# Rebalancing the closing layer norms over ScalarE, VectorE and GpSimd, with split output stores

A Trainium2 kernel in raw Bass, reviewed for correctness before it was run.

## The reference

~~~python
import numpy as np
import jax
import jax.numpy as jnp
def _softmax(x, axis=-1):
    return jax.nn.softmax(x, axis=axis)
def _gelu(x):
    return jax.nn.gelu(x, approximate=True)
def _silu(x):
    return jax.nn.silu(x)
def _sigmoid(x):
    return jax.nn.sigmoid(x)
def _layernorm(x, axis=-1, eps=1e-05):
    m = jnp.mean(x, axis=axis, keepdims=True)
    v = jnp.var(x, axis=axis, keepdims=True)
    return (x - m) / jnp.sqrt(v + eps)
def _scatter_add(tgt, idx, src, axis=0):
    return tgt.at[idx].add(src)
def _segment_sum(src, seg, n):
    return jax.ops.segment_sum(src, seg, n)
kernel_name = 'mk_seq_postln_d1_jaxref_r8_83b021'
def setup_inputs(seed: int=0):
    np.random.seed(seed)
    _w = jnp.asarray
    def _L0_attn_setup():
        import jax, jax.numpy as jnp
        import numpy as np
        B, S, D = (4, 256, 128)
        def _xavier(key, shape):
            bound = float(np.sqrt(6.0 / (shape[0] + shape[1])))
            return jax.random.uniform(key, shape, dtype=jnp.float32, minval=-bound, maxval=bound)
        key = jax.random.key(seed)
        k0, k1, k2, k3 = jax.random.split(key, 4)
        return {'embeddings': jax.random.normal(k0, (B, S, D), dtype=jnp.float32), 'W_Q': _xavier(k1, (D, D)), 'W_K': _xavier(k2, (D, D)), 'W_V': _xavier(k3, (D, D))}
    _L0_attn_in = _L0_attn_setup()
    def _L0_ffn_setup():
        import jax, jax.numpy as jnp
        import numpy as np
        TOP_K = 2
        TEMP = 0.9
        EPS = 1e-05
        B, S, D, F, E = (2, 256, 128, 512, 8)
        def _moe_forward(x, gate_w, gate_b, w1, b1, w2, b2, ln_g, ln_b):
            logits = (x @ gate_w + gate_b) / TEMP
            topk_vals, topk_idx = jax.lax.top_k(logits, TOP_K)
            keep = jax.nn.one_hot(topk_idx, E, dtype=jnp.bool_).any(-2)
            masked = jnp.where(keep, logits, -jnp.inf)
            gate_probs = jax.nn.softmax(masked, axis=-1)
            h = jnp.einsum('bsd,edf->bsef', x, w1) + b1
            h = jax.nn.gelu(h, approximate=False)
            expert_out = jnp.einsum('bsef,efd->bsed', h, w2) + b2
            out = jnp.einsum('bse,bsed->bsd', gate_probs, expert_out)
            mu = out.mean(-1, keepdims=True)
            var = out.var(-1, keepdims=True)
            out = (out - mu) / jnp.sqrt(var + EPS) * ln_g + ln_b
            return out
        key = jax.random.key(seed)
        ks = jax.random.split(key, 4)
        scale_in = 1.0 / np.sqrt(D)
        scale_ff = 1.0 / np.sqrt(F)
        return {'x': jax.random.normal(ks[0], (B, S, D), jnp.float32), 'gate_w': jax.random.normal(ks[1], (D, E), jnp.float32) * scale_in, 'gate_b': jnp.zeros((E,), jnp.float32), 'w1': jax.random.normal(ks[2], (E, D, F), jnp.float32) * scale_in, 'b1': jnp.zeros((E, F), jnp.float32), 'w2': jax.random.normal(ks[3], (E, F, D), jnp.float32) * scale_ff, 'b2': jnp.zeros((E, D), jnp.float32), 'ln_g': jnp.ones((D,), jnp.float32), 'ln_b': jnp.zeros((D,), jnp.float32)}
    _L0_ffn_in = _L0_ffn_setup()
    _d = {'L0_attn_embeddings': _L0_attn_in['embeddings'], 'L0_attn_W_Q': _L0_attn_in['W_Q'], 'L0_attn_W_K': _L0_attn_in['W_K'], 'L0_attn_W_V': _L0_attn_in['W_V'], 'L0_ffn_gate_w': _L0_ffn_in['gate_w'], 'L0_ffn_gate_b': _L0_ffn_in['gate_b'], 'L0_ffn_w1': _L0_ffn_in['w1'], 'L0_ffn_b1': _L0_ffn_in['b1'], 'L0_ffn_w2': _L0_ffn_in['w2'], 'L0_ffn_b2': _L0_ffn_in['b2'], 'L0_ffn_ln_g': _L0_ffn_in['ln_g'], 'L0_ffn_ln_b': _L0_ffn_in['ln_b']}
    _x0 = _d['L0_attn_embeddings']
    _d['L0_attn_embeddings'] = jax.random.normal(jax.random.fold_in(jax.random.key(seed), 1), (8, 512, 128), dtype=_x0.dtype)
    del _x0
    return _d
def reference(L0_attn_embeddings, L0_attn_W_Q, L0_attn_W_K, L0_attn_W_V, L0_ffn_gate_w, L0_ffn_gate_b, L0_ffn_w1, L0_ffn_b1, L0_ffn_w2, L0_ffn_b2, L0_ffn_ln_g, L0_ffn_ln_b):
    def _L0_attn_ref(embeddings, W_Q, W_K, W_V):
        import jax, jax.numpy as jnp
        import numpy as np
        B, S, D = (4, 256, 128)
        def _xavier(key, shape):
            bound = float(np.sqrt(6.0 / (shape[0] + shape[1])))
            return jax.random.uniform(key, shape, dtype=jnp.float32, minval=-bound, maxval=bound)
        _, seq_len, d = embeddings.shape
        Q = embeddings @ W_Q
        K = embeddings @ W_K
        V = embeddings @ W_V
        scale = 1.0 / jnp.sqrt(jnp.float32(d))
        scores = jnp.einsum('bqd,bkd->bqk', Q, K) * scale
        causal = jnp.tril(jnp.ones((seq_len, seq_len), dtype=bool))
        scores = jnp.where(causal[None, :, :], scores, -jnp.inf)
        probs = jax.nn.softmax(scores, axis=-1)
        return jnp.einsum('bqk,bkd->bqd', probs, V)
    def _L0_ffn_ref(x, gate_w, gate_b, w1, b1, w2, b2, ln_g, ln_b):
        import jax, jax.numpy as jnp
        import numpy as np
        TOP_K = 2
        TEMP = 0.9
        EPS = 1e-05
        B, S, D, F, E = (2, 256, 128, 512, 8)
        def _moe_forward(x, gate_w, gate_b, w1, b1, w2, b2, ln_g, ln_b):
            logits = (x @ gate_w + gate_b) / TEMP
            topk_vals, topk_idx = jax.lax.top_k(logits, TOP_K)
            keep = jax.nn.one_hot(topk_idx, E, dtype=jnp.bool_).any(-2)
            masked = jnp.where(keep, logits, -jnp.inf)
            gate_probs = jax.nn.softmax(masked, axis=-1)
            h = jnp.einsum('bsd,edf->bsef', x, w1) + b1
            h = jax.nn.gelu(h, approximate=False)
            expert_out = jnp.einsum('bsef,efd->bsed', h, w2) + b2
            out = jnp.einsum('bse,bsed->bsd', gate_probs, expert_out)
            mu = out.mean(-1, keepdims=True)
            var = out.var(-1, keepdims=True)
            out = (out - mu) / jnp.sqrt(var + EPS) * ln_g + ln_b
            return out
        return _moe_forward(x, gate_w, gate_b, w1, b1, w2, b2, ln_g, ln_b)
    x = L0_attn_embeddings
    x = _layernorm(x + _L0_attn_ref(x, L0_attn_W_Q, L0_attn_W_K, L0_attn_W_V), axis=-1)
    x = _layernorm(x + _L0_ffn_ref(x, L0_ffn_gate_w, L0_ffn_gate_b, L0_ffn_w1, L0_ffn_b1, L0_ffn_w2, L0_ffn_b2, L0_ffn_ln_g, L0_ffn_ln_b), axis=-1)
    return x
_drawn_inputs = setup_inputs
def setup_inputs(seed=0):
    import zlib
    import numpy as np
    out = dict(_drawn_inputs(seed))
    spreads = {'L0_ffn_gate_b': (0.0, 0.1),
     'L0_ffn_b1': (0.0, 0.1),
     'L0_ffn_b2': (0.0, 0.1),
     'L0_ffn_ln_g': (1.0, 0.2),
     'L0_ffn_ln_b': (0.0, 0.1)}
    factors = {}
    for name, (base, spread) in spreads.items():
        noise = np.random.default_rng([zlib.crc32(name.encode()), seed]).standard_normal(out[name].shape)
        drawn = base * np.exp(spread * noise) if base else spread * noise
        out[name] = jnp.asarray(drawn.astype(out[name].dtype))
    for name, factor in factors.items():
        out[name] = (out[name] * factor).astype(out[name].dtype)
    return out
~~~

## The kernel before

This version passed the check below.

Parts that the change does not touch are left out, as marked.

~~~python
from contextlib import ExitStack
import concourse.bass as bass
from concourse import mybir
F32 = mybir.dt.float32
F16 = mybir.dt.float16
BF16 = mybir.dt.bfloat16
I32 = mybir.dt.int32
U32 = mybir.dt.uint32
U8 = mybir.dt.uint8
ALU = mybir.AluOpType
ACT = mybir.ActivationFunctionType
AX = mybir.AxisListType
P = 128
GROUPS = (4, 4)
UNROLL = 16
LAG = 2
TEMPERATURE = 0.9
EPS = 1e-5
WSCALE = 64.0
MASKED = -1e30
RSQRT_MAGIC = float(0x5F3759DF)
def moe_block(nc, emb, W_Q, W_K, W_V, gate_w, gate_b, w1, b1, w2, b2, ln_g, ln_b, out):
    B, S, D = emb.shape
    E, _, F = w1.shape
    TB = S // P
    NT = B * TB
    N = NT * P
    FC = F // P
    TOPK = 2
    SCALE = float(D) ** -0.5
# ... lines 31 to 36 left out
    J = sum(group_tiles)
    BODIES = -(-J // UNROLL)
    LAST = J - (BODIES - 1) * UNROLL
    JP = BODIES * UNROLL
    PREFILL = JP // B
    assert JP % B == 0
    SPLIT = group_first[1] // UNROLL
    ROW = D + 2
    GATE, BACK = D, D + 1
    slots = nc.dram_tensor("slots", [JP * P, ROW], F32, kind="Internal").ap()
    returned = nc.dram_tensor("returned", [TOPK * N + JP * P, D], F32, kind="Internal").ap()
    ctx = ExitStack()
    with ctx:
        def sb(name, shape, dt=F32):
            return ctx.enter_context(nc.sbuf_tensor(name, shape, dt))
        def sem(name):
            return ctx.enter_context(nc.semaphore(name))
# ... lines 54 to 71 left out
        OFF = [P * i * (i + 1) // 2 for i in range(TB + 1)]
# ... lines 73 to 96 left out
        NG = max(GROUPS) * TB * TOPK
# ... lines 98 to 106 left out
        HB = 4
# ... lines 108 to 111 left out
        W = 2 * F
        wf = sb("wf", [P, 2, W])
        PART = 2 * W + P
        experts = sb("experts", [P, E * PART], F16)
        BW, LO = F + D, 32
# ... lines 117 to 126 left out
        SETS = [(t0, t0 + n * TB // 2, g) for g, n in enumerate(GROUPS)
                for t0 in (group_b0[g] * TB, group_b0[g] * TB + n * TB // 2)]
        TA = group_b0[1] * TB
        SUM_BODIES = TA // UNROLL
        SUM_FROM = BODIES - 1 - SUM_BODIES
        pair = [rows[:, k, :, 0:D] for k in range(TOPK)]
        sum_stats = sb("sum_stats", [P, NT, 6])
        sum_moments = sb("sum_moments", [P, NT, 2])
        sum_var, sum_tmp = sb("sum_var", [P, NT]), sb("sum_tmp", [P, NT])
        sum_rstd, sum_shift = sb("sum_rstd", [P, NT]), sb("sum_shift", [P, NT])
        bank = [ctx.enter_context(nc.psum_tensor(f"bank{i}", [P, 512], F32)) for i in range(8)]
# ... lines 138 to 140 left out
        def prefix_psum(g):
            return (A1, S01)[g][:, 0:2 * TOPK * GROUPS[g] * TB * E]
        const_ready = sem("const_ready")
        ones_ready = sem("ones_ready")
# ... lines 145 to 161 left out
        halves_ready, x1_kept = sem("halves_ready"), sem("x1_kept")
        rows_copied = [sem(f"rows_copied{g}") for g in range(len(GROUPS))]
        logits_psum, logits_read = sem("logits_psum"), sem("logits_read")
        chosen_ready = sem("chosen_ready")
        route_psum, route_read = sem("route_psum"), sem("route_read")
        egap_ready = sem("egap_ready")
        dispatch_ready, numbers_ready = sem("dispatch_ready"), sem("numbers_ready")
        dispatched = [sem(f"dispatched{g}") for g in range(len(GROUPS))]
        ws_ready = sem("ws_ready")
        wh_ready, wl_ready = sem("wh_ready"), sem("wl_ready")
        bias_loaded, bias_ready = sem("bias_loaded"), sem("bias_ready")
        slot_loaded = [sem(f"slot_loaded{s}") for s in range(HB)]
        meta_loaded = sem("meta_loaded")
        wait_held = sem("wait_held")
        slotT_psum, slotT_ready = sem("slotT_psum"), sem("slotT_ready")
        h_psum, gelu_ready, h_split = sem("h_psum"), sem("gelu_ready"), sem("h_split")
        y_psum, y_low_ready, y_ready = sem("y_psum"), sem("y_low_ready"), sem("y_ready")
        y_returned = [sem(f"y_returned{g}") for g in range(len(GROUPS))]
        pair_loaded = [sem(f"pair_loaded{i}") for i in range(len(SETS))]
        moments_ready = [sem(f"moments_ready{i}") for i in range(len(SETS))]
        normed = [sem(f"normed{i}") for i in range(len(SETS))]
        x1_ready, scaled = sem("x1_ready"), sem("scaled")
        summed = [sem(f"summed{i}") for i in range(len(SETS))]
        res_ready, stored = [sem(f"res_ready{i}") for i in range(len(SETS))], sem("stored")
        NCONST, FIRST_CONST = 14, 7
        UNITS = 3
        UNIT = [(0, 1), (2,), (3,)]
        block = ctx.enter_context(nc.Block())
        emb_t = emb.rearrange("b (t p) d -> b p t d", p=P)
        def halves_of(b):
            return rows[:].bitcast(F16)[:, 0, bass.ds(b * TB, TB), :]
        def load_pair(engine, i, t0, t1):
            for k in range(TOPK):
                engine.dma_start(pair[k][:, t0:t1, :],
                                 returned[k * N + t0 * P:k * N + t1 * P, :].rearrange("(t p) d -> p t d", p=P)).then_inc(pair_loaded[i], 16)
        def wf_chunks(k):
            return wf[:, k, :].rearrange("p (c d) -> p c d", d=P)
        def chunks(e, low):
            return experts[:, bass.ds(e * PART, 2 * W)].rearrange("p (c k d) -> p c k d", k=2, d=P)[:, :, low, :]
        @block.sync
        def _(sp):
            def batch(x, b):
                return x[b] if isinstance(b, int) else x[bass.ds(b, 1)].rearrange("a p t d -> (a p) t d")
            def prefill(b):
                sp.dma_start(slots[bass.ds(b * (PREFILL * P), PREFILL * P), :].rearrange("(j p) w -> p j w", p=P),
                             y[:, bass.ds(b * PREFILL, PREFILL), :]).then_inc(prefilled, 16)
            def keep_x1(b):
                sp.wait_ge(xn_ready, b + 1)
                sp.dma_start(x1[:, bass.ds(b * TB, TB), :], xn[:]).then_inc(x1_kept, 16)
            def copy_rows(b, group):
                tiles = bass.ds(b * TB, TB)
                sp.wait_ge(halves_ready, b + 1)
                sp.dma_start(rows[:, 1, tiles, 0:D], rows[:, 0, tiles, 0:D]).then_inc(rows_copied[group], 16)
            def load_x_in(b):
                sp.wait_ge(xT_psum, b)
                sp.dma_start(x_in[:], batch(emb_t, b)).then_inc(x_in_loaded, 16)
            def load_x_res(b):
                sp.wait_ge(attn_read, b)
                sp.dma_start(x_res[:], batch(emb_t, b)).then_inc(x_res_loaded, 16)
            def load_experts(pair):
                for k in range(2):
                    e = 2 * pair + k
                    if not isinstance(e, int) or e >= 2:
                        sp.wait_ge(wl_ready, e - 1)
                    sp.dma_start(wf[:, k, 0:F], w1[bass.ds(e, 1)].rearrange("a p f -> (a p) f")).then_inc(ew_loaded[k], 16)
# ... lines 227 to 243 left out
            for row, src, n in ((gb, gate_b, E), (lng, ln_g, D), (lnb, ln_b, D)):
                sp.dma_start(row[:], src.rearrange("(a e) -> a e", a=1).broadcast_to([P, n])).then_inc(small_loaded, 16)
            for r in (0, LO):
                sp.dma_start(bias_f[r:r + E, 0:F], b1).then_inc(bias_loaded, 16)
# ... lines 248 to 264 left out
            for b in (B - 2, B - 1):
                keep_x1(b)
                copy_rows(b, 1)
            for g in range(len(GROUPS)):
                sp.wait_ge(dispatched[g], 16 * TOPK * GROUPS[g] * TB)
                i0, i1 = ((0, SPLIT), (SPLIT, BODIES))[g]
                def slot_loads(i, first=False):
                    if not first:
                        sp.wait_ge(meta_loaded, 16 * i)
                    sp.dma_start(slot_meta[:, bass.ds(i * UNROLL, UNROLL), :],
                                 slots[bass.ds(i * (UNROLL * P), UNROLL * P), GATE:ROW]
                                 .rearrange("(j p) w -> p j w", p=P)).then_inc(meta_loaded, 16)
                    first_slot = i * (UNROLL * P) if isinstance(i, int) else sp.snap(i * (UNROLL * P))
                    for s in range(UNROLL):
                        if not first:
                            sp.wait_ge(slotT_psum, i * UNROLL + (s - HB + 1))
                            sp.sem_inc(wait_held, 1)
                        elif s >= HB:
                            sp.wait_ge(slotT_psum, s - HB + 1)
                        if isinstance(i, int) and i == SUM_FROM and s == LAG:
                            sp.wait_ge(y_returned[0], 16 * group_tiles[0])
                            for n, (t0, t1, _) in enumerate(SETS[0:2]):
                                load_pair(sp, n, t0, t1)
                        sp.dma_start(slot_x[:, s % HB, :], slots[bass.ds(first_slot + s * P, P), 0:D]).then_inc(slot_loaded[s % HB], 16)
                if i0 == 0:
                    slot_loads(0, first=True)
                    i0 = 1
                with sp.Fori(i0, min(i1, SUM_FROM)) as i:
                    slot_loads(i)
                for i in range(SUM_FROM, i1):
                    slot_loads(i)
            sp.wait_ge(y_returned[1], 16 * group_tiles[1])
            for i, (t0, t1, g) in enumerate(SETS):
                if g == 1:
                    load_pair(sp, i, t0, t1)
            out_p = out.rearrange("b (t p) d -> p (b t) d", p=P)
            for i, (t0, t1, g) in enumerate(SETS):
                sp.wait_ge(res_ready[i], 1)
                sp.dma_start(out_p[:, t0:t1, :], pair[1][:, t0:t1, :]).then_inc(stored, 16)
            sp.wait_ge(stored, 16 * len(SETS))
        @block.tensor
        def _(pe):
            def transpose_x(b):
                pe.wait_ge(x_in_loaded, (b + 1) * 16)
                if not isinstance(b, int) or b:
                    pe.wait_ge(v_ready, b)
                for t in range(TB):
                    m = nc.tensor.transpose(A0[:, t * P:(t + 1) * P], x_in[:, t, :], ident[:])
                m.then_inc(xT_psum, 1)
            def project_g(b):
                pe.wait_ge(xT_ready, b + 1)
                nc.tensor.matmul(A0[:], mqk[:], xT[:], start=True, stop=True).then_inc(g_psum, 1)
            def project_v(b):
                pe.wait_ge(g_ready, b + 1)
                for t in range(TB):
                    m = nc.tensor.matmul(A0[:, t * P:(t + 1) * P], xT[:, t * P:(t + 1) * P], wv[:], start=True, stop=True)
                m.then_inc(v_psum, 1)
            def scores(b):
                pe.wait_ge(g_ready, b + 1)
                if not isinstance(b, int) or b:
                    pe.wait_ge(probs_ready, b * UNITS)
                for u in range(UNITS):
# ... lines 327 to 330 left out
            def transpose_probs(b, u):
                bk = (T0, T1, T0)[u]
                pe.wait_ge(probs_ready, b * UNITS + (u + 1))
                if u == 2:
                    pe.wait_ge(pT_ready, b * UNITS + 1)
                elif u == 0 and (not isinstance(b, int) or b):
                    pe.wait_ge(pT_ready, b * UNITS)
                o0 = OFF[UNIT[u][0]]
# ... lines 339 to 343 left out
            def weigh_values(b, u):
                pe.wait_ge(pT_ready, b * UNITS + (u + 1))
                if u == 0:
                    pe.wait_ge(v_ready, b + 1)
                    if not isinstance(b, int) or b:
                        pe.wait_ge(attn_read, b)
                for i in UNIT[u]:
# ... lines 351 to 356 left out
            def transpose_xn(b):
                pe.wait_ge(xn_ready, b + 1)
                if not isinstance(b, int) or b:
                    pe.wait_ge(logits_read, b)
                for t in range(TB):
# ... lines 362 to 412 left out
            ROUTE_AT = group_b0[1] + 1
# ... lines 414 to 495 left out
        def _(act):
# ... lines 497 to 530 left out
            def weights_high(e, k):
                act.wait_ge(ws_ready, e + 1)
                nc.scalar.activation(chunks(e, 0), wf_chunks(k), ACT.Copy).then_inc(wh_ready, 1)
            def step(b, first=False, last=False, pair=None, routes=False):
                if not last:
                    copy_xT(b + 1)
                copy_probsT(b, 0)
                copy_probsT(b, 1)
                if not last:
                    copy_g(b + 1)
                if pair is not None:
                    weights_high(2 * pair, 0)
                    weights_high(2 * pair + 1, 1)
                if routes:
                    gate_exp(0)
# ... lines 546 to 561 left out
            act.wait_ge(wT_psum, 1)
            nc.scalar.activation(wqkT[:], A1[:, 0:2 * P], ACT.Copy).then_inc(wT_ready, 1)
            act.wait_ge(m_psum, 1)
            nc.scalar.activation(mqk[:], A1[:, 2 * P:3 * P], ACT.Copy, scale=SCALE).then_inc(m_ready, 1)
            copy_xT(0)
            copy_g(0)
            copy_v(0)
            exponentials(0)
            step(0, first=True)
            ROUTE_AT = group_b0[1] + 1
            step(1, pair=0)
            with act.Fori(2, E // 2 + 1) as b:
                step(b, pair=b - 1)
            step(ROUTE_AT, routes=True)
            with act.Fori(ROUTE_AT + 1, B - 1) as b:
                step(b)
            step(B - 1, last=True)
            normalise_x(B - 1)
            copy_xnT(B - 1)
            gate_exp(1)
            nc.scalar.activation(h[:, 0, 0:1], ones[:, 0:1], ACT.Gelu)
            def normalise(i, second, tiles=None):
                t0, t1, g = SETS[i]
                act.wait_ge(moments_ready[i], second + 1)
                for t in tiles or range(t0, t1):
                    m = nc.scalar.activation(pair[second][:, t, :], pair[0][:, t, :], ACT.Identity,
                                             bias=sum_shift[:, t:t + 1], scale=sum_rstd[:, t:t + 1])
                    if t == t1 - 1:
                        m.then_inc(res_ready[i] if second else normed[i], 1)
            def copy_slots(j, s):
                act.wait_ge(slotT_psum, j + 1)
                nc.scalar.activation(slot_xT[:, s % 2, :], psT[s % 2][:, 0:P].bitcast(F16), ACT.Copy).then_inc(slotT_ready, 1)
            def gelu(j, s):
                act.wait_ge(h_psum, j + 1)
                nc.scalar.activation(h[:, s % 2, :], psH[s % 2][:], ACT.Gelu, scale=1.0 / WSCALE).then_inc(gelu_ready, 1)
            def weigh_low(j, s):
                nc.scalar.activation(y_low[:, s % HB, :], psY[s % HB][:, D:2 * D], ACT.Copy,
                                     scale=slot_meta[:, bass.ds(j, 1), 0:1].rearrange("p a d -> p (a d)")).then_inc(y_low_ready, 1)
            def body(i, first=False, last=False):
                act.wait_ge(meta_loaded, (i + 1) * 16)
                tiles = LAST if last else UNROLL
                for s in range(tiles):
                    if s < tiles - 1 or not last:
                        copy_slots(i * UNROLL + (s + 1), s + 1)
                    gelu(i * UNROLL + s, s)
                    if not first or s >= LAG:
                        weigh_low(i * UNROLL + (s - LAG), (s - LAG) % UNROLL)
                    if last and s >= LAST - 2:
                        t0 = SETS[0][0] + 2 * (s - LAST + 2)
                        normalise(0, 0, range(t0, t0 + 2))
            copy_slots(0, 0)
            body(0, first=True)
            with act.Fori(1, BODIES - 1) as i:
                body(i)
            body(BODIES - 1, last=True)
            for s in range(LAG):
                act.wait_ge(y_psum, J - LAG + s + 1)
                weigh_low(J - LAG + s, (J - LAG + s) % UNROLL)
            normalise(0, 0, range(SETS[0][0] + 4, SETS[0][1]))
            normalise(1, 0)
            normalise(0, 1)
            normalise(2, 0)
            normalise(1, 1)
            normalise(2, 1)
        @block.vector
        def _(dve):
            def maxima(b):
                for u in range(UNITS):
                    dve.wait_ge(scores_psum, b * UNITS + (u + 1))
                    for i in UNIT[u]:
                        m = nc.vector.reduce_max(negmax[:, bass.ds(b * TB + i, 1)], score[i], AX.X, negate=True)
                    m.then_inc(negmax_ready, 1)
            def residual(b):
                dve.wait_ge(attn_psum, b + 1)
                nc.vector.reciprocal(rinv[:], rowsum[:, bass.ds(b * TB, TB)])
                dve.drain()
                dve.wait_ge(x_res_loaded, (b + 1) * 16)
                if not isinstance(b, int) or b:
                    dve.wait_ge(xn_ready, b)
                for t in range(TB):
                    m = nc.vector.scalar_tensor_tensor(out=z[:, t, :], in0=O[:, t * P:(t + 1) * P], scalar=rinv[:, t:t + 1],
                                                       in1=x_res[:, t, :], op0=ALU.mult, op1=ALU.add)
                m.then_inc(attn_read, 1)
            def rsqrt_step(i, r, variance, tmp):
                v = nc.vector
                if i == 0:
                    v.tensor_scalar(r.bitcast(I32), variance.bitcast(I32), -0.5, RSQRT_MAGIC, ALU.mult, ALU.add)
                elif i in (1, 5):
                    v.tensor_tensor(tmp, r, r, ALU.mult)
                elif i == 2:
                    v.tensor_tensor(tmp, tmp, variance, ALU.mult)
                elif i == 3:
                    v.scalar_tensor_tensor(out=tmp, in0=tmp, scalar=-10.0 / 3.0, in1=tmp, op0=ALU.add, op1=ALU.mult)
                elif i == 4:
                    v.scalar_tensor_tensor(out=r, in0=tmp, scalar=5.0, in1=r, op0=ALU.add, op1=ALU.mult)
                elif i == 6:
                    v.scalar_tensor_tensor(out=tmp, in0=tmp, scalar=-0.5 * 0.375 ** 3, in1=variance, op0=ALU.mult, op1=ALU.mult)
                else:
                    v.scalar_tensor_tensor(out=r, in0=tmp, scalar=1.5 * 0.375, in1=r, op0=ALU.add, op1=ALU.mult)
            def norm_and_choose(b, norm=True, choose=True):
                v = nc.vector
                c = b - 1
                ctiles = bass.ds(c * TB, TB)
# ... lines 665 to 668 left out
                if choose:
                    dve.wait_ge(logits_psum, b)
                    v.tensor_tensor(logits[:], A1[:, 0:TB * E].rearrange("p (t e) -> p t e", t=TB),
                                    gb[:].rearrange("p (a e) -> p a e", a=1).broadcast_to([P, TB, E]), ALU.add).then_inc(logits_read, 1)
                dve.drain()
                if norm:
                    for t in range(TB):
# ... lines 676 to 695 left out
                if norm:
# ... lines 697 to 700 left out
                    v.scalar_tensor_tensor(out=shift[:].rearrange("p (t a) -> p t a", a=1), in0=moments[:, :, 0:1], scalar=-1.0,
                                           in1=rstd[:].rearrange("p (t a) -> p t a", a=1), op0=ALU.mult, op1=ALU.mult).then_inc(rstd_ready, 1)
            def low_halves(b):
                dve.wait_ge(high_ready, b + 1)
                x_high, x_low = halves_of(b)[:, :, 0:D], halves_of(b)[:, :, D:2 * D]
                nc.vector.tensor_tensor(x_low, xn[:], x_high, ALU.subtract).then_inc(halves_ready, 1)
            def step(b, first=False, last=False):
                residual(b)
# ... lines 709 to 713 left out
            def split_biases():
                dve.wait_ge(bias_loaded, 64)
                v, low = nc.vector, slice(LO, LO + E)
                v.tensor_scalar(bias_f[low, :], bias_f[low, :], WSCALE, None, ALU.mult).then_inc(bias_ready, 1)
                v.tensor_scalar(bias[0:E, :], bias_f[0:E, :], WSCALE, None, ALU.mult).then_inc(bias_ready, 1)
                dve.wait_ge(bias_ready, 2)
                v.tensor_copy(bias_t[low, :], bias_f[low, :]).then_inc(bias_ready, 1)
                dve.wait_ge(bias_ready, 3)
                v.tensor_tensor(bias[low, :], bias_f[low, :], bias_t[low, :], ALU.subtract).then_inc(bias_ready, 2)
            ROUTE_LINKS = 14
            def assign_link(g, q):
# ... lines 725 to 758 left out
                elif q == 10:
                    v.tensor_copy(rows[:, 0, t0:t0 + n, GATE], gate_p)
                    v.tensor_tensor(rows[:, 1, t0:t0 + n, GATE], gate_p, q_, ALU.mult)
                    v.tensor_scalar(slot_of[:, g, 0:m], slot_f[:, 0:m], float(group_first[g] * P), None,
                                    ALU.add).then_inc(dispatch_ready, 1)
                elif q == 11:
                    v.tensor_tensor(passed[:, 0:nt, :],
# ... lines 766 to 769 left out
                else:
                    v.tensor_scalar(expert_of[:, j0:j0 + nt], passed_n[:, 0:nt], float(E - 1), None, ALU.min).then_inc(numbers_ready, 1)
            nc.vector.memset(running[:, 0, :], 0.0)
            nc.vector.memset(ones[:], 1.0).then_inc(ones_ready, 1)
            dve.wait_ge(ones_ready, 1)
            maxima(0)
            ROUTE_AT = group_b0[1] + 1
# ... lines 777 to 791 left out
            dve.drain()
            def split(i, s, sums=False, chain=None, route=None):
                dve.wait_ge(gelu_ready, i * UNROLL + (s + 1))
                nc.vector.tensor_copy(hh[:, s % HB, :], h[:, s % 2, :])
                if sums:
                    t = (i - SUM_FROM) * UNROLL + s
                    for n, (t0, t1, _) in enumerate(SETS[0:2]):
                        if t == t0:
                            dve.wait_ge(pair_loaded[n], 16 * TOPK)
                    z_, other = (x[:, t, :] for x in pair)
                    nc.vector.tensor_tensor(z_, z_, other, ALU.add)
                if chain is not None:
                    moments_link(chain, 0, TA)
                if route is not None:
                    assign_link(1, route)
                dve.drain()
                nc.vector.tensor_tensor(hl[:, s % HB, :], h[:, s % 2, :], hh[:, s % HB, :], ALU.subtract).then_inc(h_split, 1)
                if sums:
                    nc.vector.bn_stats(sum_stats[:, t, :], z_)
            def weigh(j, s):
                tile = bass.ds(j, 1)
                flat = "p a d -> p (a d)"
                dve.wait_ge(y_low_ready, j + 1)
                nc.vector.scalar_tensor_tensor(out=y[:, tile, 0:D].rearrange(flat), in0=psY[s % HB][:, 0:D],
                                               scalar=slot_meta[:, tile, 0:1].rearrange(flat), in1=y_low[:, s % HB, :],
                                               op0=ALU.mult, op1=ALU.add).then_inc(y_ready, 1)
            def body(i, first=False, last=False, sums=False, chain=None):
                dve.wait_ge(meta_loaded, (i + 1) * 16)
                for s in range(LAST if last else UNROLL):
                    split(i, s, sums, None if chain is None or chain + s >= LINKS else chain + s,
                          2 * s + 1 if first and 2 * s + 1 < ROUTE_LINKS else None)
                    if not first or s >= LAG:
                        weigh(i * UNROLL + (s - LAG), (s - LAG) % UNROLL)
                    if first and 2 * s + 2 < ROUTE_LINKS:
                        assign_link(1, 2 * s + 2)
                        dve.drain()
            LINKS = 12
            def moments_link(q, t0, t1):
                rstd_, var_, tmp_ = sum_rstd[:, t0:t1], sum_var[:, t0:t1], sum_tmp[:, t0:t1]
                one = "p (t a) -> p t a"
                if q < 2:
                    half = (t0 + t1) // 2
                    for t in (range(t0, half), range(half, t1))[q]:
                        nc.vector.bn_aggr(sum_moments[:, t, :], sum_stats[:, t, :])
                elif q == 2:
                    nc.vector.tensor_scalar(var_.rearrange(one, a=1), sum_moments[:, t0:t1, 1:2], EPS, None, ALU.add)
                elif q < LINKS - 1:
                    rsqrt_step(q - 3, rstd_, var_, tmp_)
                else:
                    for i, (u0, u1, g) in enumerate(SETS):
                        if t0 <= u0 and u1 <= t1:
                            nc.vector.scalar_tensor_tensor(out=sum_shift[:, u0:u1].rearrange(one, a=1), in0=sum_moments[:, u0:u1, 0:1],
                                                           scalar=-1.0, in1=sum_rstd[:, u0:u1].rearrange(one, a=1),
                                                           op0=ALU.mult, op1=ALU.mult).then_inc(moments_ready[i], 1)
            body(0, first=True)
            with dve.Fori(1, SUM_FROM) as i:
                body(i)
            for i in range(SUM_FROM, SUM_FROM + SUM_BODIES):
                body(i, sums=True)
            body(BODIES - 1, chain=0, last=True)
            for s in range(LAG):
                weigh(J - LAG + s, (J - LAG + s) % UNROLL)
            def moments_of(t0, t1):
                for t in range(t0, t1):
                    nc.vector.bn_stats(sum_stats[:, t, :], pair[0][:, t, :])
                for q in range(LINKS):
                    if q != 1:
                        dve.drain()
                    moments_link(q, t0, t1)
            def add_pair(i):
                t0, t1, g = SETS[i]
                dve.wait_ge(pair_loaded[i], 16 * TOPK)
                nc.vector.tensor_tensor(pair[0][:, t0:t1, :], pair[0][:, t0:t1, :], pair[1][:, t0:t1, :], ALU.add)
                dve.drain()
            def scale_and_add(i):
                t0, t1, g = SETS[i]
                z_ = pair[0][:, t0:t1, :]
                nc.vector.tensor_tensor(z_, z_, lng[:].rearrange("p (a d) -> p a d", a=1).broadcast_to([P, t1 - t0, D]), ALU.mult)
                dve.drain()
                nc.vector.tensor_tensor(z_, z_, x1[:, t0:t1, :], ALU.add)
                dve.drain()
            def normalise(i, second):
                t0, t1, g = SETS[i]
                for t in range(t0, t1):
                    m = nc.vector.tensor_scalar(pair[second][:, t, :], pair[0][:, t, :], sum_moments[:, t, 0:1],
                                                sum_rstd[:, t:t + 1], ALU.subtract, ALU.mult)
                return m
            first_, a1, b0, b1 = SETS
            dve.wait_ge(normed[0], 1)
            dve.wait_ge(x1_ready, 1)
            scale_and_add(0)
            moments_of(first_[0], first_[1])
            add_pair(2)
            dve.wait_ge(summed[1], 1)
            moments_of(a1[0], b0[1])
            add_pair(3)
            moments_of(b1[0], b1[1])
            dve.drain()
            normalise(3, 0)
            dve.drain()
            scale_and_add(3)
            dve.wait_ge(summed[2], 1)
            moments_of(b0[0], b1[1])
            dve.drain()
            normalise(3, 1).then_inc(res_ready[3], 1)
        @block.gpsimd
        def _(pool):
            made = sem("made")
            g = nc.gpsimd
            g.memset(ident[:], 0.0).then_inc(made, 1)
            g.memset(wscale[:], WSCALE).then_inc(const_ready, 1)
            g.memset(mask[:], 0.0).then_inc(made, 1)
            g.memset(before[:], 1.0).then_inc(made, 1)
            g.memset(ones_h[:], 1.0).then_inc(const_ready, 1)
            pool.wait_ge(made, 3)
            g.affine_select(out=ident[:], in_=ident[:], compare_op=ALU.not_equal, fill=1.0, base=0,
                            pattern=[[-1, P]], channel_multiplier=1).then_inc(const_ready, 1)
            g.affine_select(out=mask[:], in_=mask[:], compare_op=ALU.is_ge, fill=MASKED, base=0,
                            pattern=[[-1, P]], channel_multiplier=1).then_inc(const_ready, 1)
            g.affine_select(out=before[:], in_=before[:], compare_op=ALU.is_gt, fill=0.0, base=0,
                            pattern=[[1, P]], channel_multiplier=-1).then_inc(const_ready, 1)
            pool.wait_ge(const_ready, 5)
            g.tensor_copy(ident_h[:], ident[:]).then_inc(const_ready, 1)
            g.tensor_copy(ident_b[:], ident[:]).then_inc(const_ready, 1)
            g.iota(expert_id[:], [[1, E]], base=0, channel_multiplier=0, allow_small_or_imprecise_dtypes=True).then_inc(const_ready, 1)
            g.iota(tile_start[:], [[P, max(group_tiles)]], base=0, channel_multiplier=0,
                   allow_small_or_imprecise_dtypes=True).then_inc(const_ready, 1)
            g.iota(rows[:, :, :, BACK].bitcast(I32), [[N, TOPK], [P, NT]], base=0, channel_multiplier=1).then_inc(const_ready, 1)
            g.memset(y[:], 0.0).then_inc(made, 1)
            pool.wait_ge(made, 4)
            g.iota(y[:, :, BACK].bitcast(I32), [[P, JP]], base=TOPK * N, channel_multiplier=1).then_inc(const_ready, 1)
            g.memset(expert_of[:], 0).then_inc(const_ready, 1)
            g.memset(bias[:], 0.0).then_inc(const_ready, 1)
            by_expert = experts[:].rearrange("p (e m) -> p e m", e=E)[:, :, 2 * W:PART]
            g.memset(by_expert, 0.0).then_inc(made, 1)
            pool.wait_ge(made, 5)
            g.affine_select(out=by_expert, in_=by_expert, compare_op=ALU.not_equal, fill=1.0, base=0,
                            pattern=[[-1, E], [0, P]], channel_multiplier=1).then_inc(made, 1)
            pool.wait_ge(made, 6)
            g.affine_select(out=by_expert, in_=by_expert, compare_op=ALU.not_equal, fill=1.0, base=-LO,
                            pattern=[[-1, E], [0, P]], channel_multiplier=1).then_inc(const_ready, 1)
            def split_experts(pair):
                for k in range(2):
                    pool.wait_ge(ew_loaded[k], pair * 32 + 32)
                    g.tensor_tensor(wf[:, k, :], wf[:, k, :], wscale[:].broadcast_to([P, W]), ALU.mult).then_inc(ws_ready, 1)
                for k in range(2):
                    e = 2 * pair + k
                    pool.wait_ge(wh_ready, e + 1)
                    g.tensor_tensor(chunks(e, 1), wf_chunks(k), chunks(e, 0), ALU.subtract).then_inc(wl_ready, 1)
            def dispatch(gr, t0, t1):
                n = GROUPS[gr] * TB
                for t in range(t0, t1):
                    for k in range(TOPK):
                        c = k * n + t
                        g.indirect_dma_start(slots, bass.IndirectOffsetOnAxis(ap=slot_of[:, gr, c:c + 1], axis=0),
                                             rows[:, k, group_b0[gr] * TB + t, :], None).then_inc(dispatched[gr], 16)
            with pool.Fori(0, E // 2) as p:
                split_experts(p)
            pool.wait_ge(dispatch_ready, 1)
            pool.wait_ge(prefilled, 16 * -(-group_tiles[0] // PREFILL))
            pool.wait_ge(rows_copied[0], 16 * GROUPS[0])
            dispatch(0, 0, GROUPS[0] * TB)
            def give_back(j0, j1, gr):
                for j in range(j0, j1):
                    pool.wait_ge(y_ready, j + 1)
                    g.indirect_dma_start(returned, bass.IndirectOffsetOnAxis(ap=slot_meta[:, j, 1:2].bitcast(U32), axis=0),
                                         y[:, j, 0:D], None).then_inc(y_returned[gr], 16)
            pool.wait_ge(x1_kept, 16 * B)
            for b in range(B):
                x1_b = x1[:, b * TB:(b + 1) * TB, :]
                ins = g.tensor_tensor(x1_b, x1_b, lnb[:].rearrange("p (a d) -> p a d", a=1).broadcast_to([P, TB, D]), ALU.add)
            ins.then_inc(x1_ready, 1)
            EARLY = 2
            give_back(0, EARLY, 0)
            pool.wait_ge(dispatch_ready, 2)
            pool.wait_ge(prefilled, 16 * B)
            pool.wait_ge(rows_copied[1], 16 * GROUPS[1])
            dispatch(1, 0, GROUPS[1] * TB)
            give_back(EARLY, group_first[1], 0)
            give_back(group_first[1], J, 1)
            for n, i in enumerate((1, 2)):
                t0, t1, _ = SETS[i]
                z_ = pair[0][:, t0:t1, :]
                pool.wait_ge(normed[i], 1)
                g.tensor_tensor(z_, z_, lng[:].rearrange("p (a d) -> p a d", a=1).broadcast_to([P, t1 - t0, D]),
                                ALU.mult).then_inc(scaled, 1)
                pool.wait_ge(scaled, n + 1)
                g.tensor_tensor(z_, z_, x1[:, t0:t1, :], ALU.add).then_inc(summed[i], 1)
_INS = ["L0_attn_embeddings", "L0_attn_W_Q", "L0_attn_W_K", "L0_attn_W_V", "L0_ffn_gate_w", "L0_ffn_gate_b",
        "L0_ffn_w1", "L0_ffn_b1", "L0_ffn_w2", "L0_ffn_b2", "L0_ffn_ln_g", "L0_ffn_ln_b"]
def kernel(**inputs):
    import numpy as _np
    import concourse.bacc as _bacc
    from concourse import mybir as _mybir
    from concourse.bass_utils import run_bass_kernel_spmd as _run
    nc = _bacc.Bacc("TRN2", target_bir_lowering=False, num_devices=1)
    arrays, args = {}, []
    for name in _INS:
        a = _np.ascontiguousarray(inputs[name])
        arrays[f"in_{name}_dram"] = a
        args.append(nc.dram_tensor(f"in_{name}_dram", a.shape, _mybir.dt.from_np(a.dtype), kind="ExternalInput").ap())
    shape = arrays["in_L0_attn_embeddings_dram"].shape
    args.append(nc.dram_tensor("out_0_dram", shape, _mybir.dt.float32, kind="ExternalOutput").ap())
    moe_block(nc, *args)
    r = _run(nc, [arrays], core_ids=[0])
    return r.results[0]["out_0_dram"]
~~~

## The change

The change shortens the tail of the kernel, where the two closing layer norms run over four sets of eight token tiles. The pair addition of the last set moves to GpSimd, and the normalisations of sets 0, 2 and 3 are divided by tiles between ScalarE and VectorE so that both engines finish at about the same time. Sets 2 and 3 are stored in halves, so the first halves leave while the second halves are still being computed. `normed` and `res_ready` now count finished pieces instead of whole sets.

~~~diff
--- before.py
+++ after.py
@@ -179,9 +179,9 @@
         y_returned = [sem(f"y_returned{g}") for g in range(len(GROUPS))]
         pair_loaded = [sem(f"pair_loaded{i}") for i in range(len(SETS))]
         moments_ready = [sem(f"moments_ready{i}") for i in range(len(SETS))]
         normed = [sem(f"normed{i}") for i in range(len(SETS))]
-        x1_ready, scaled = sem("x1_ready"), sem("scaled")
+        x1_ready, scaled, added = sem("x1_ready"), sem("scaled"), sem("added")
         summed = [sem(f"summed{i}") for i in range(len(SETS))]
         res_ready, stored = [sem(f"res_ready{i}") for i in range(len(SETS))], sem("stored")
         NCONST, FIRST_CONST = 14, 7
         UNITS = 3
@@ -297,12 +297,16 @@
             for i, (t0, t1, g) in enumerate(SETS):
                 if g == 1:
                     load_pair(sp, i, t0, t1)
             out_p = out.rearrange("b (t p) d -> p (b t) d", p=P)
-            for i, (t0, t1, g) in enumerate(SETS):
-                sp.wait_ge(res_ready[i], 1)
-                sp.dma_start(out_p[:, t0:t1, :], pair[1][:, t0:t1, :]).then_inc(stored, 16)
-            sp.wait_ge(stored, 16 * len(SETS))
+            half = TB
+            stores = [(0, 1, 0, 2 * half), (1, 1, 0, 2 * half),
+                      (3, 1, 0, half), (2, 1, 0, half), (3, 2, half, 2 * half), (2, 3, half, 2 * half)]
+            for i, count, first, end in stores:
+                t0 = SETS[i][0]
+                sp.wait_ge(res_ready[i], count)
+                sp.dma_start(out_p[:, t0 + first:t0 + end, :], pair[1][:, t0 + first:t0 + end, :]).then_inc(stored, 16)
+            sp.wait_ge(stored, 16 * len(stores))
         @block.tensor
         def _(pe):
             def transpose_x(b):
                 pe.wait_ge(x_in_loaded, (b + 1) * 16)
@@ -579,16 +583,15 @@
             normalise_x(B - 1)
             copy_xnT(B - 1)
             gate_exp(1)
             nc.scalar.activation(h[:, 0, 0:1], ones[:, 0:1], ACT.Gelu)
-            def normalise(i, second, tiles=None):
-                t0, t1, g = SETS[i]
+            def normalise(i, second, first=0, end=TB * 2):
+                t0 = SETS[i][0]
                 act.wait_ge(moments_ready[i], second + 1)
-                for t in tiles or range(t0, t1):
+                for t in range(t0 + first, t0 + end):
                     m = nc.scalar.activation(pair[second][:, t, :], pair[0][:, t, :], ACT.Identity,
                                              bias=sum_shift[:, t:t + 1], scale=sum_rstd[:, t:t + 1])
-                    if t == t1 - 1:
-                        m.then_inc(res_ready[i] if second else normed[i], 1)
+                m.then_inc(res_ready[i] if second else normed[i], 1)
             def copy_slots(j, s):
                 act.wait_ge(slotT_psum, j + 1)
                 nc.scalar.activation(slot_xT[:, s % 2, :], psT[s % 2][:, 0:P].bitcast(F16), ACT.Copy).then_inc(slotT_ready, 1)
             def gelu(j, s):
@@ -606,24 +609,26 @@
                     gelu(i * UNROLL + s, s)
                     if not first or s >= LAG:
                         weigh_low(i * UNROLL + (s - LAG), (s - LAG) % UNROLL)
                     if last and s >= LAST - 2:
-                        t0 = SETS[0][0] + 2 * (s - LAST + 2)
-                        normalise(0, 0, range(t0, t0 + 2))
+                        q = 2 * (s - LAST + 2)
+                        normalise(0, 0, q, q + 2)
             copy_slots(0, 0)
             body(0, first=True)
             with act.Fori(1, BODIES - 1) as i:
                 body(i)
             body(BODIES - 1, last=True)
             for s in range(LAG):
                 act.wait_ge(y_psum, J - LAG + s + 1)
                 weigh_low(J - LAG + s, (J - LAG + s) % UNROLL)
-            normalise(0, 0, range(SETS[0][0] + 4, SETS[0][1]))
+            normalise(0, 0, 4, 6)
             normalise(1, 0)
             normalise(0, 1)
             normalise(2, 0)
+            normalise(3, 0, 0, 4)
             normalise(1, 1)
-            normalise(2, 1)
+            normalise(2, 1, 0, 4)
+            normalise(2, 1, 4, 6)
         @block.vector
         def _(dve):
             def maxima(b):
                 for u in range(UNITS):
@@ -857,44 +862,54 @@
                 for q in range(LINKS):
                     if q != 1:
                         dve.drain()
                     moments_link(q, t0, t1)
-            def add_pair(i):
-                t0, t1, g = SETS[i]
-                dve.wait_ge(pair_loaded[i], 16 * TOPK)
-                nc.vector.tensor_tensor(pair[0][:, t0:t1, :], pair[0][:, t0:t1, :], pair[1][:, t0:t1, :], ALU.add)
-                dve.drain()
-            def scale_and_add(i):
-                t0, t1, g = SETS[i]
-                z_ = pair[0][:, t0:t1, :]
-                nc.vector.tensor_tensor(z_, z_, lng[:].rearrange("p (a d) -> p a d", a=1).broadcast_to([P, t1 - t0, D]), ALU.mult)
-                dve.drain()
-                nc.vector.tensor_tensor(z_, z_, x1[:, t0:t1, :], ALU.add)
-                dve.drain()
-            def normalise(i, second):
-                t0, t1, g = SETS[i]
-                for t in range(t0, t1):
+            def normalise(i, second, first, end):
+                t0 = SETS[i][0]
+                for t in range(t0 + first, t0 + end):
                     m = nc.vector.tensor_scalar(pair[second][:, t, :], pair[0][:, t, :], sum_moments[:, t, 0:1],
                                                 sum_rstd[:, t:t + 1], ALU.subtract, ALU.mult)
                 return m
+            def times_ln_g(i, first, end):
+                t0 = SETS[i][0]
+                z_ = pair[0][:, t0 + first:t0 + end, :]
+                nc.vector.tensor_tensor(z_, z_, lng[:].rearrange("p (a d) -> p a d", a=1).broadcast_to([P, end - first, D]), ALU.mult)
+            def plus_residual(i, first, end):
+                t0 = SETS[i][0]
+                z_ = pair[0][:, t0 + first:t0 + end, :]
+                nc.vector.tensor_tensor(z_, z_, x1[:, t0 + first:t0 + end, :], ALU.add)
             first_, a1, b0, b1 = SETS
-            dve.wait_ge(normed[0], 1)
+            normalise(0, 0, 6, 8)
+            dve.drain()
+            dve.wait_ge(normed[0], 3)
             dve.wait_ge(x1_ready, 1)
-            scale_and_add(0)
+            times_ln_g(0, 0, 8)
+            dve.drain()
+            plus_residual(0, 0, 8)
+            dve.drain()
             moments_of(first_[0], first_[1])
-            add_pair(2)
+            dve.wait_ge(pair_loaded[2], 16 * TOPK)
+            nc.vector.tensor_tensor(pair[0][:, b0[0]:b0[1], :], pair[0][:, b0[0]:b0[1], :], pair[1][:, b0[0]:b0[1], :], ALU.add)
+            dve.drain()
             dve.wait_ge(summed[1], 1)
             moments_of(a1[0], b0[1])
-            add_pair(3)
+            dve.wait_ge(added, 1)
             moments_of(b1[0], b1[1])
             dve.drain()
-            normalise(3, 0)
+            normalise(3, 0, 4, 8)
             dve.drain()
-            scale_and_add(3)
+            times_ln_g(3, 4, 8)
+            dve.wait_ge(normed[3], 1)
+            times_ln_g(3, 0, 4)
+            dve.drain()
+            plus_residual(3, 0, 8)
+            dve.drain()
             dve.wait_ge(summed[2], 1)
             moments_of(b0[0], b1[1])
             dve.drain()
-            normalise(3, 1).then_inc(res_ready[3], 1)
+            normalise(3, 1, 0, 4).then_inc(res_ready[3], 1)
+            normalise(3, 1, 4, 8).then_inc(res_ready[3], 1)
+            normalise(2, 1, 6, 8).then_inc(res_ready[2], 1)
         @block.gpsimd
         def _(pool):
             made = sem("made")
             g = nc.gpsimd
@@ -976,8 +991,12 @@
                 g.tensor_tensor(z_, z_, lng[:].rearrange("p (a d) -> p a d", a=1).broadcast_to([P, t1 - t0, D]),
                                 ALU.mult).then_inc(scaled, 1)
                 pool.wait_ge(scaled, n + 1)
                 g.tensor_tensor(z_, z_, x1[:, t0:t1, :], ALU.add).then_inc(summed[i], 1)
+                if n == 0:
+                    t0, t1, _ = SETS[3]
+                    pool.wait_ge(pair_loaded[3], 16 * TOPK)
+                    g.tensor_tensor(pair[0][:, t0:t1, :], pair[0][:, t0:t1, :], pair[1][:, t0:t1, :], ALU.add).then_inc(added, 1)
 _INS = ["L0_attn_embeddings", "L0_attn_W_Q", "L0_attn_W_K", "L0_attn_W_V", "L0_ffn_gate_w", "L0_ffn_gate_b",
         "L0_ffn_w1", "L0_ffn_b1", "L0_ffn_w2", "L0_ffn_b2", "L0_ffn_ln_g", "L0_ffn_ln_b"]
 def kernel(**inputs):
     import numpy as _np
~~~

## The check

The check is the build for the chip, then a run in the instruction-level simulator with its race detector on. The run must end, and the outputs must be finite and agree with the reference within bounds. The ways it can end:

A. it passes
B. a data race: two accesses to the same memory (SBUF, PSUM or DRAM) that nothing orders, a PSUM bank conflict among them
C. a semaphore race: a wait that different increments can meet, or an increment or clear that is not ordered with a wait and can change what the wait sees
D. deadlock or hang: instructions wait on each other for ever, whether the build finds the cycle, the simulator stops, or the run times out
E. NaN or inf turns up in an output or on the way
F. wrong values: finite, but they differ from the reference by more than the check allows
G. a read of memory that was never written or still holds another tile's data, or an access out of bounds
H. the build refuses the kernel: no space, an operand or instruction that the hardware rules do not allow, or a check of the builder such as low-precision accumulation
I. the chip stops the program with an error

## The review, before the run

With `GROUPS = (4, 4)` and `TB = 4`, `SETS` is tiles 0–8, 8–16, 16–24 and 24–32. The default `end=TB * 2` therefore covers a whole set.

**`normed[0]`.** ScalarE now increments on every call: twice in the last body (tiles 0–2 and 2–4) and once for `normalise(0, 0, 4, 6)`. That makes three, and VectorE waits `normed[0], 3`. VectorE normalises tiles 6–8 itself and drains before `times_ln_g(0, 0, 8)`. The `sum_rstd` and `sum_moments` it reads come from chain links that later `split` drains have flushed. Safe.

**Set 3 addition on GpSimd.** It waits `pair_loaded[3], 16 * TOPK`, which is two DMAs or 32, and signals `added`. VectorE waits `added` before `moments_of(b1[0], b1[1])`. VectorE's later writes of `pair[1]` in set 3 are ordered behind GpSimd's read by the same wait. Safe.

**Set 3, first norm.** ScalarE takes tiles 24–28 after `moments_ready[3]` reaches 1. VectorE takes 28–32 and waits `normed[3], 1` before multiplying 24–28. That wait also protects `sum_shift` and `sum_rstd` before the final `moments_of(b0[0], b1[1])` overwrites them. The set 2 constants are protected through `normed[2]`, GpSimd and `summed[2]`. Safe.

**VectorE hazards.** Each dependent step (normalise, times, plus, `bn_stats`) has a `dve.drain()` in between. The two `times_ln_g` calls on set 3 touch disjoint tiles. Safe.

**Deadlock.** The chain is `normed[1]`, `summed[1]`, `moments_ready[2]`, `normed[2]`, `summed[2]`. GpSimd places `added` between `summed[1]` and its wait on `normed[2]`. VectorE needs `added` only after `moments_of(a1[0], b0[1])`, which has already released ScalarE's `normalise(2, 0)`. ScalarE's later `normalise(1, 1)` needs nothing new. No cycle.

**Stores.** There are six stores and a final wait of 96. The ranges cover all 32 tiles once. `res_ready[0]` and `res_ready[1]` each get one increment. `res_ready[3]` gets two, both from VectorE in program order, so counts 1 and 2 name the right halves.

**`res_ready[2]`, the least trusted place.** It receives three increments from two engines:
- ScalarE `normalise(2, 1, 0, 4)`: tiles 16–20.
- ScalarE `normalise(2, 1, 4, 6)`: tiles 20–22.
- VectorE `normalise(2, 1, 6, 8).then_inc(res_ready[2], 1)`: tiles 22–24.

The entry `(2, 1, 0, half)` makes the sync engine wait for count 1 and then store tiles 16–20. That is right only if ScalarE's first increment arrives first. Both engines start from the same final `moments_of`, and nothing after it orders them. ScalarE is released by `moments_ready[2]` reaching 2. VectorE goes on through eight tiles of set 3 and two of set 2 without waiting for ScalarE.

If VectorE arrives first, count 1 is met while `pair[1]` in tiles 16–20 may still hold the loaded expert row. The earlier wait on `res_ready[3]` proves only VectorE's progress, so it does not close the gap. The last store's wait for 3 is sound because it needs all three.

The timing is also close. By the Trainium skill's "VectorE: DVE Perf Modes" cycle table, four 128-element ScalarE tiles take about 4 × 352 / 1.2 GHz ≈ 1.2 µs. Ten fp32 VectorE tiles at the 2× rate take about 10 × 122 / 0.96 GHz ≈ 1.3 µs. ScalarE probably wins in one run, giving right numbers, but a detector that asks which increments can satisfy a wait should object. Reporting it as a data race on `pair[1]` is the next likeliest outcome.

**Numerics and build.** VectorE's `(x - mean) * rstd` equals ScalarE's scale-and-shift form up to rounding. Shapes match, and GpSimd touches only SBUF. One semaphore is added.

Chances: A 16%, B 11%, C 67%, D 2%, E 0.5%, F 2%, G 0.5%, H 0.5%, I 0.5%.

Forecast: C

## The result

The version failed with a semaphore race.

~~~text
SemaphoreRace: SP (I-457) waits for semaphore $187 res_ready2 >= 1, which can be met by Activation (I-5528) (incremented it to 1) and also by DVE (I-6930) (incremented it to 3): on hardware the wait may pass after either.
~~~

## The repair

A later version passed the same check. Against the failing version:

~~~diff
--- before.py
+++ after.py
@@ -177,18 +177,19 @@
         h_psum, gelu_ready, h_split = sem("h_psum"), sem("gelu_ready"), sem("h_split")
         y_psum, y_low_ready, y_ready = sem("y_psum"), sem("y_low_ready"), sem("y_ready")
         y_returned = [sem(f"y_returned{g}") for g in range(len(GROUPS))]
         pair_loaded = [sem(f"pair_loaded{i}") for i in range(len(SETS))]
         moments_ready = [sem(f"moments_ready{i}") for i in range(len(SETS))]
         normed = [sem(f"normed{i}") for i in range(len(SETS))]
         x1_ready, scaled, added = sem("x1_ready"), sem("scaled"), sem("added")
         summed = [sem(f"summed{i}") for i in range(len(SETS))]
         res_ready, stored = [sem(f"res_ready{i}") for i in range(len(SETS))], sem("stored")
+        rest_ready = sem("rest_ready")
         NCONST, FIRST_CONST = 14, 7
         UNITS = 3
         UNIT = [(0, 1), (2,), (3,)]
         block = ctx.enter_context(nc.Block())
         emb_t = emb.rearrange("b (t p) d -> b p t d", p=P)
         def halves_of(b):
             return rows[:].bitcast(F16)[:, 0, bass.ds(b * TB, TB), :]
         def load_pair(engine, i, t0, t1):
             for k in range(TOPK):
@@ -294,21 +295,23 @@
                 for i in range(SUM_FROM, i1):
                     slot_loads(i)
             sp.wait_ge(y_returned[1], 16 * group_tiles[1])
             for i, (t0, t1, g) in enumerate(SETS):
                 if g == 1:
                     load_pair(sp, i, t0, t1)
             out_p = out.rearrange("b (t p) d -> p (b t) d", p=P)
             half = TB
             stores = [(0, 1, 0, 2 * half), (1, 1, 0, 2 * half),
-                      (3, 1, 0, half), (2, 1, 0, half), (3, 2, half, 2 * half), (2, 3, half, 2 * half)]
-            for i, count, first, end in stores:
+                      (3, 1, 0, half), (2, 1, 0, half), (3, 2, half, 2 * half), (2, 2, half, 2 * half)]
+            for n, (i, count, first, end) in enumerate(stores):
                 t0 = SETS[i][0]
+                if n == len(stores) - 1:
+                    sp.wait_ge(rest_ready, 1)
                 sp.wait_ge(res_ready[i], count)
                 sp.dma_start(out_p[:, t0 + first:t0 + end, :], pair[1][:, t0 + first:t0 + end, :]).then_inc(stored, 16)
             sp.wait_ge(stored, 16 * len(stores))
         @block.tensor
         def _(pe):
             def transpose_x(b):
                 pe.wait_ge(x_in_loaded, (b + 1) * 16)
                 if not isinstance(b, int) or b:
                     pe.wait_ge(v_ready, b)
@@ -902,19 +905,19 @@
             times_ln_g(3, 0, 4)
             dve.drain()
             plus_residual(3, 0, 8)
             dve.drain()
             dve.wait_ge(summed[2], 1)
             moments_of(b0[0], b1[1])
             dve.drain()
             normalise(3, 1, 0, 4).then_inc(res_ready[3], 1)
             normalise(3, 1, 4, 8).then_inc(res_ready[3], 1)
-            normalise(2, 1, 6, 8).then_inc(res_ready[2], 1)
+            normalise(2, 1, 6, 8).then_inc(rest_ready, 1)
         @block.gpsimd
         def _(pool):
             made = sem("made")
             g = nc.gpsimd
             g.memset(ident[:], 0.0).then_inc(made, 1)
             g.memset(wscale[:], WSCALE).then_inc(const_ready, 1)
             g.memset(mask[:], 0.0).then_inc(made, 1)
             g.memset(before[:], 1.0).then_inc(made, 1)
             g.memset(ones_h[:], 1.0).then_inc(const_ready, 1)
~~~

## Which parts matter

Each of these was run through the same check:

- only the part of the repair at lines 186 to 186 (from `NCONST, FIRST_CONST = 14, 7`) of the failing version: failed with a semaphore race, as before
- the repair without its part at lines 303 to 306 (from `(3, 1, 0, half), (2, 1, 0, half), (3, 2, half, 2 * half), (2, 3, half,`) of the failing version: deadlocked ("DeadlockException: Deadlock detected! / simulate(): machine quiescent with 5 timeline(s) still parked — deadlock: /   core 0 I-461: parked on SemWait { wait: SyncWait { sync_type: semaphore, id: 187, ant_name: Some("res_ready2"), wait_mode: sem_ge_imm, wait_value: Some(3), wait_reg: None }, receive_overhead_ns: 0 }")
- the repair without its part at lines 911 to 911 (from `normalise(2, 1, 6, 8).then_inc(res_ready[2], 1)`) of the failing version: failed with a semaphore race, as before

## Why

`res_ready[2]` became a counter with two writers, and one wait reads a low count of it as a statement about one of them.

Three instructions raise it, each by 1:

- ScalarE, `normalise(2, 1, 0, 4)`: tiles 16–20 of `pair[1]`.
- ScalarE, `normalise(2, 1, 4, 6)`: tiles 20–22.
- VectorE, `normalise(2, 1, 6, 8).then_inc(res_ready[2], 1)`: tiles 22–24.

The store entry `(2, 1, 0, half)` makes the sync engine run `sp.wait_ge(res_ready[i], count)` with count 1 and then copy tiles 16–20 out. Those tiles are finished only by the first ScalarE call, but a count of 1 says only that some increment has arrived.

Nothing orders VectorE's increment behind ScalarE's first. Both follow the final `moments_of(b0[0], b1[1])`: ScalarE through `moments_ready[2]` reaching 2, VectorE by its own program order. After it VectorE runs its last three calls without waiting for ScalarE. The sync engine's earlier wait on `res_ready[3]` shows only VectorE's progress.

The message matches. "(incremented it to 1)" for Activation and "(incremented it to 3)" for DVE mean that in this run ScalarE supplied 1, and by count also 2, and VectorE supplied 3. The checker objects because VectorE's increment could equally have met the `>= 1` wait.

The repair gives VectorE's piece its own semaphore. Two edits work as a pair:

- `normalise(2, 1, 6, 8).then_inc(rest_ready, 1)` leaves `res_ready[2]` with ScalarE increments only. They come from one instruction stream, so count 1 now means tiles 16–20.
- The store list asks for `(2, 2, half, 2 * half)`, and the last store also runs `sp.wait_ge(rest_ready, 1)`. It thereby covers tiles 20–22 from ScalarE and 22–24 from VectorE.

This is a cure: each count now implies the data that its store reads. It does not merely silence the check.

The runs of parts decide what is needed:

- The declaration `rest_ready = sem("rest_ready")` alone leaves the race. It only supplies a name for the other two edits.
- With VectorE's line left as it was, the race remains, although the final store has been changed. The moved increment is what removes the race.
- With the store list left as it was, the run deadlocks. In code order the waiter is the last store before the sync engine's final `stored` wait. The two ScalarE increments are that engine's last statements, and VectorE's last line now raises `rest_ready`. So `res_ready[2]` stops at 2 while the store waits for `wait_value: Some(3)`. This is a shortfall in the count, not a cycle, and the parked line printed shows the unmet wait.

The other rebalancing of the original change stays untouched in the version that passed: `added`, the count of 3 on `normed[0]`, the set 3 halves and the moved tiles. None of it had to be changed.

The evidence does not settle whether the failing run's output values were right. It also does not say whether the checker would have accepted the mixed-engine wait for 3, had the wait for 1 not been there.

## On a chip

It could do harm: the Trainium skill's "Trainium Architecture — The Big Picture" says that engines run independent instruction streams and synchronise only through semaphores, so VectorE may increment first. The sync engine could then store tiles 16–20 while `pair[1]` still holds the loaded expert rows there, giving finite wrong output without an error. No chip run is shown, and the simulated run happened to take the good order, so how often it would strike is unknown.

## The review in hindsight

The review named the cause and the letter. The deciding step was to list the three increments of `res_ready[2]` by engine and tile range, and then ask what count 1 proves: "makes the sync engine wait for count 1 and then store tiles 16–20. That is right only if ScalarE's first increment arrives first." It also closed the tempting escape, that the earlier `res_ready[3]` wait orders the two, by noting that this shows VectorE's progress only.

One supporting argument was rough, though its conclusion, that ScalarE probably comes first, held in the run. The timing estimate gave ScalarE about 0.29 µs a tile and VectorE about 1.3 µs for its ten tiles. On those figures ScalarE's second increment, after six tiles, would come near 1.8 µs and so after VectorE's. The tool shows VectorE raising the semaphore to 3, after both of ScalarE's.

The review took the VectorE row of 58 fixed cycles. The skill page "VectorE: DVE Perf Modes" itself says that this row under-predicts, with a measured fixed term near 150. At about 214 cycles a tile, ten tiles take about 2.2 µs, but the ScalarE figure and the engines' start times were not rechecked, so this does not explain the observed order. The verdict did not rest on this estimate.

## What to carry to other kernels

When a change splits work that one engine used to finish between two engines, list every increment of the completion semaphore by engine. For each wait below the full total, check whether just one set of increments can bring the semaphore to its count, and whether that set includes those for the data the waiter reads. If not, one cure is to give each engine its own semaphore, as the repair did, and to change the waiter's count and add its wait on the new semaphore in the same edit, since moving the increment alone left the store waiting for 3 and deadlocked.
